# A change to a kernel

A Trainium2 kernel in Tile for eight cores. Each change is traced through the code before it is run; then its result is given, and at the end why.

## The inputs

From the reference program:

~~~python
kernel_name = 'mk_seq_postln_d1_jaxref_r8_1ad984'
~~~

The reference program's inputs, by name, type and shape, before any split over the cores:

~~~text
L0_attn_x: bfloat16 [8, 512, 256]
L0_attn_Wq: bfloat16 [256, 256]
L0_attn_Wk: bfloat16 [64, 256]
L0_attn_Wv: bfloat16 [64, 256]
L0_attn_Wo: bfloat16 [256, 256]
L0_ffn_w_gate: bfloat16 [256, 1024]
L0_ffn_w_up: bfloat16 [256, 1024]
L0_ffn_w_down: bfloat16 [1024, 256]
~~~

## The kernel

This version passes the check below.

~~~python
import numpy as np
import ml_dtypes
import concourse.bass as bass
import concourse.tile as tile
from concourse import mybir
BF = mybir.dt.bfloat16
F32 = mybir.dt.float32
A = mybir.AluOpType
F = mybir.ActivationFunctionType
SCALE = 8.0 ** -0.5
EPS = 1e-5
S, D, H, G = 512, 256, 32, 8
SETS = [(0, 0), (0, 1), (0, 2), (1, 0), (1, 1), (1, 2), (2, 0), (2, 1)]
BLOCKS = [(0, 128), (128, 128), (256, 128), (384, 128)]
def input_shard_spec():
    return {"L0_attn_x": (("core_a", "core_b", "hbm"), None, None)}
def _consts():
    ident = np.eye(128, dtype=np.float32)
    pq = np.zeros((128, 256), np.float32)
    for i in range(3):
        for r in range(4):
            for d in range(8):
                rho, col = 32 * i + 8 * r + d, 32 * r + 8 * i + d
                pq[rho, col] = 1.0
                e, sgn = (d - 4, 1.0) if d >= 4 else (d + 4, -1.0)
                pq[32 * i + 8 * r + e, 128 + col] = sgn
    pkv = np.zeros((128, 192), np.float32)
    for g in range(G):
        for d in range(8):
            c = 8 * g + d
            pkv[c, c] = 1.0
            e, sgn = (d - 4, 1.0) if d >= 4 else (d + 4, -1.0)
            pkv[8 * g + e, 64 + c] = sgn
            pkv[64 + c, 128 + c] = 1.0
    sel = np.zeros((128, 8, 128), np.float32)
    ones = np.zeros((128, 24), np.float32)
    par_of = (np.arange(128) // 32) % 2
    ones[:, 16] = par_of == 0
    ones[:, 17] = par_of == 1
    for s, (t, i) in enumerate(SETS):
        for r in range(4):
            for d in range(8):
                sel[8 * s + d, s, 32 * r + 8 * i + d] = 1.0
            ones[32 * r + 24 + i, 2 * s + r % 2] = 1.0
            ones[32 * r + 27 + i, 2 * s + r % 2] = 1.0
    inv = 1.0 / 10000.0 ** (np.arange(0, 8, 2, dtype=np.float32) / 8)
    fr = np.einsum("i,j->ij", np.arange(S, dtype=np.float32), inv.astype(np.float32))
    emb = np.concatenate([fr, fr], -1)
    cos = np.tile(np.cos(emb).T, (16, 1))
    sin = np.tile(np.sin(emb).T, (16, 1))
    parts = [ident, pq, pkv, ones, cos, sin, sel.reshape(128, 1024)]
    return [p.astype(np.float32) for p in parts]
def kernel(tc, ins, outs):
    nc = tc.nc
    out = outs[0]
    x = ins["L0_attn_x"]
    ident, pq, pkv, ones, cos, sin, sel = _consts()
    bf = ml_dtypes.bfloat16
    c_early = nc.inline_tensor(np.concatenate([ident, pq, pkv, ones], 1).astype(bf), name="c_early")
    c_trig = nc.inline_tensor(np.concatenate([cos, sin], 1).astype(bf), name="c_trig")
    c_sel = nc.inline_tensor(sel[:64].astype(bf), name="c_sel")
    NE = 128 + 256 + 192 + 24
    import contextlib
    with contextlib.ExitStack() as es:
        cp = es.enter_context(tc.tile_pool(name="const", bufs=1))
        wp = es.enter_context(tc.tile_pool(name="work", bufs=2))
        pp = es.enter_context(tc.tile_pool(name="probs", bufs=4))
        ce = cp.tile([128, NE], BF, name="ce")
        trig = cp.tile([128, 2, S], BF, name="trig")
        selt = cp.tile([64, 8, 128], BF, name="selt")
        xs = cp.tile([128, 4, D], BF, name="xs")
        wq = cp.tile([96, 3, D], BF, name="wq")
        wkv = cp.tile([128, D], BF, name="wkv")
        wo = cp.tile([128, 2, D], BF, name="wo")
        wg = cp.tile([128, 2, 1024], BF, name="wg")
        wu = cp.tile([128, 2, 1024], BF, name="wu")
        wd = cp.tile([128, 2, 4, D], BF, name="wd")
        nc.sync.dma_start(out=xs[:], in_=x[0, :, :].rearrange("(t p) d -> p t d", p=128))
        nc.scalar.dma_start(out=ce[:], in_=c_early[:, :])
        nc.gpsimd.dma_start(out=wkv[:64, :], in_=ins["L0_attn_Wk"][:, :])
        nc.gpsimd.dma_start(out=wkv[64:, :], in_=ins["L0_attn_Wv"][:, :])
        nc.sync.dma_start(out=wq[:, 0:2, :], in_=ins["L0_attn_Wq"][0:192, :].rearrange("(t p) d -> p t d", p=96))
        nc.sync.dma_start(out=wq[:64, 2, :], in_=ins["L0_attn_Wq"][192:256, :])
        nc.scalar.dma_start(out=trig[:], in_=c_trig[:, :].rearrange("p (a s) -> p a s", a=2))
        nc.gpsimd.dma_start(out=selt[:], in_=c_sel[:, :].rearrange("p (a s) -> p a s", a=8))
        nc.sync.dma_start(out=wo[:], in_=ins["L0_attn_Wo"][:, :].rearrange("(t p) d -> p t d", p=128))
        nc.sync.dma_start(out=wg[:], in_=ins["L0_ffn_w_gate"][:, :].rearrange("(t p) i -> p t i", p=128))
        nc.sync.dma_start(out=wu[:], in_=ins["L0_ffn_w_up"][:, :].rearrange("(t p) i -> p t i", p=128))
        nc.sync.dma_start(out=wd[:], in_=ins["L0_ffn_w_down"][:, :].rearrange("(h j r) n -> j h r n", h=2, r=4))
        idt = ce[:, 0:128]
        pqt = ce[:, 128:384]
        pkvt = ce[:, 384:576]
        onesf = cp.tile([128, 24], F32, name="onesf")
        nc.vector.tensor_copy(onesf[:], ce[:, 576:600])
        mhalf = cp.tile([128, 1], F32, name="mhalf")
        nc.gpsimd.memset(mhalf[:], -0.5)
        xT = cp.tile([128, 2, S], BF, name="xT")
        wqT = cp.tile([128, 2, 3, 256], BF, name="wqT")
        wkvT = cp.tile([128, 2, 192], BF, name="wkvT")
        woT = cp.tile([128, 2, D], BF, name="woT")
        QT = cp.tile([128, 3, S], BF, name="QT")
        KR = cp.tile([64, S], BF, name="KR")
        KF = cp.tile([128, 8, S], BF, name="KF")
        KP = [[cp.tile([128, S], BF, name="KP%d_%d" % (i, j)) for j in range(2)] for i in range(8)]
        V = cp.tile([128, 4, G, 9], BF, name="V")
        nc.gpsimd.memset(V[:, :, :, 8:9], 1.0)
        with tc.tile_pool(name="ps0", bufs=4, space=bass.MemoryType.PSUM) as ps0:
            for kt in range(2):
                pt = ps0.tile([128, S], BF, name="pt", tag="ps")
                for tt in range(4):
                    nc.tensor.transpose(pt[:, tt * 128:(tt + 1) * 128], xs[:, tt, kt * 128:(kt + 1) * 128], idt)
                if kt == 0:
                    nc.vector.tensor_copy(xT[:, kt, :], pt[:])
                else:
                    nc.scalar.copy(xT[:, kt, :], pt[:])
            for kt in range(2):
                pw = ps0.tile([128, 192], F32, name="pw", tag="ps")
                nc.tensor.matmul(pw[:], wkv[:, kt * 128:(kt + 1) * 128], pkvt, start=True, stop=True)
                nc.vector.tensor_copy(wkvT[:, kt, :], pw[:])
            for t in range(3):
                n = 96 if t < 2 else 64
                pw = ps0.tile([128, 2, 256], F32, name="pwq", tag="ps")
                for kt in range(2):
                    nc.tensor.matmul(pw[:, kt, :], wq[:n, t, kt * 128:(kt + 1) * 128], pqt[:n, :], start=True, stop=True)
                nc.scalar.copy(wqT[:, :, t, :], pw[:])
            def rope(dst, np_, lhs_a, lhs_r):
                pa = ps0.tile([128, S], F32, name="pa", tag="ps")
                pr = ps0.tile([128, S], F32, name="pr", tag="ps")
                for kt in range(2):
                    nc.tensor.matmul(pa[:np_, :], lhs_a(kt), xT[:, kt, :], start=kt == 0, stop=kt == 1)
                for kt in range(2):
                    nc.tensor.matmul(pr[:np_, :], lhs_r(kt), xT[:, kt, :], start=kt == 0, stop=kt == 1)
                ta = wp.tile([128, S], F32, name="ta")
                tb = wp.tile([128, S], F32, name="tb")
                nc.vector.tensor_tensor(ta[:np_, :], pa[:np_, :], trig[:np_, 0, :], op=A.mult)
                nc.vector.tensor_tensor(tb[:np_, :], pr[:np_, :], trig[:np_, 1, :], op=A.mult)
                nc.vector.tensor_tensor(dst, ta[:np_, :], tb[:np_, :], op=A.add)
            rope(KR[:, :], 64, lambda kt: wkvT[:, kt, 0:64], lambda kt: wkvT[:, kt, 64:128])
            def build_kp(s):
                pk = ps0.tile([128, S], F32, name="pk", tag="ps")
                nc.tensor.matmul(pk[:], selt[:, s, :], KR[:], start=True, stop=True)
                nc.scalar.copy(KF[:, s, :], pk[:])
                for par in range(2):
                    eng = nc.vector if s == 0 else nc.gpsimd
                    eng.tensor_scalar(KP[s][par][:], KF[:, s, :], onesf[:, 16 + par:17 + par], onesf[:, 2 * s + par:2 * s + par + 1], op0=A.mult, op1=A.add)
            for t in range(3):
                rope(QT[:, t, :], 128, lambda kt: wqT[:, kt, t, 0:128], lambda kt: wqT[:, kt, t, 128:256])
                if t == 0:
                    build_kp(0)
                    build_kp(1)
                    build_kp(2)
                    for kt in range(4):
                        pv = ps0.tile([128, 64], F32, name="pv", tag="ps")
                        for k2 in range(2):
                            nc.tensor.matmul(pv[:], xT[:, k2, kt * 128:(kt + 1) * 128], wkvT[:, k2, 128:192], start=k2 == 0, stop=k2 == 1)
                        nc.vector.tensor_copy(V[:, kt, :, 0:8], pv[:].rearrange("p (g d) -> p g d", g=G))
            for s in range(3, 8):
                build_kp(s)
            for kt in range(2):
                pt = ps0.tile([128, D], BF, name="pto", tag="ps")
                for ot in range(2):
                    nc.tensor.transpose(pt[:, ot * 128:(ot + 1) * 128], wo[:, ot, kt * 128:(kt + 1) * 128], idt)
                nc.vector.tensor_copy(woT[:, kt, :], pt[:])
        psS = es.enter_context(tc.tile_pool(name="psS", bufs=2, space=bass.MemoryType.PSUM))
        psM = es.enter_context(tc.tile_pool(name="psM", bufs=2, space=bass.MemoryType.PSUM))
        psF = es.enter_context(tc.tile_pool(name="psF", bufs=1, space=bass.MemoryType.PSUM))
        def scores_exp(b0, bn, heads):
            nh = len(heads)
            sc = psS.tile([128, 1024], F32, name="sc")
            scv = sc[:].rearrange("p (h k q) -> p h k q", h=nh, k=4)
            half = nh // 2
            for kt in range(4):
                for j in range(half):
                    for jj in (j, j + half):
                        s, r = divmod(heads[jj], 4)
                        p = 64 * (r // 2)
                        nc.tensor.matmul(scv[:, jj, kt, :], KP[s][r % 2][p:p + 64, kt * 128:(kt + 1) * 128],
                                         QT[p:p + 64, SETS[s][0], b0:b0 + bn], start=True, stop=True)
            pr = pp.tile([128, 1024], BF, name="pr")
            nc.scalar.activation(pr[:], sc[:], F.Exp, scale=SCALE)
            return pr[:].rearrange("p (h k q) -> p h k q", h=nh, k=4)
        def av(o, pr, heads, bn):
            for j, h in enumerate(heads):
                for kt in range(4):
                    nc.tensor.matmul(o[:bn, h, :], pr[:, j, kt, :], V[:, kt, h // 4, :], start=kt == 0, stop=kt == 3)
        def layernorm(dst, y, bn):
            st = wp.tile([128, 6], F32, name="st")
            mv = wp.tile([128, 2], F32, name="mv")
            ve = wp.tile([128, 1], F32, name="ve")
            rs = wp.tile([128, 1], F32, name="rs")
            nc.vector.bn_stats(st[:bn, :], y)
            nc.vector.bn_aggr(mv[:bn, :], st[:bn, :])
            nc.vector.tensor_scalar(ve[:bn, :], mv[:bn, 1:2], EPS, None, op0=A.add)
            nc.gpsimd.tensor_tensor(rs[:bn, :], ve[:bn, :], mhalf[:bn, :], op=A.pow)
            nc.vector.tensor_scalar(dst, y, mv[:bn, 0:1], rs[:bn, :], op0=A.subtract, op1=A.mult)
        def post(bi, o):
            b0, bn = BLOCKS[bi]
            last = bi == len(BLOCKS) - 1
            def gap(n=1):
                if not last:
                    for _ in range(n):
                        yield
            rd = wp.tile([128, H], F32, name="rd")
            on = wp.tile([128, H, 8], BF, name="on")
            nc.vector.reciprocal(rd[:bn, :], o[:bn, :, 8])
            nc.vector.tensor_tensor(on[:bn], o[:bn, :, 0:8], rd[:bn, :].unsqueeze(2).to_broadcast([bn, H, 8]), op=A.mult)
            yield from gap(2)
            onf = on[:].rearrange("p h d -> p (h d)")
            pt = psM.tile([128, 2, 128], BF, name="pt2", tag="om")
            for kt in range(2):
                nc.tensor.transpose(pt[:, kt, :bn], onf[:bn, kt * 128:(kt + 1) * 128], idt[:bn, :bn])
            oT = wp.tile([128, 2, 128], BF, name="oT")
            nc.vector.tensor_copy(oT[:, :, :bn], pt[:, :, :bn])
            yield from gap()
            pw = psM.tile([128, D], F32, name="pwo", tag="om")
            for kt in range(2):
                nc.tensor.matmul(pw[:bn, :], oT[:, kt, :bn], woT[:, kt, :], start=kt == 0, stop=kt == 1)
            y = wp.tile([128, D], F32, name="y")
            tt, p0 = divmod(b0, 128)
            nc.vector.tensor_tensor(y[:bn, :], pw[:bn, :], xs[p0:p0 + bn, tt, :], op=A.add)
            x1 = wp.tile([128, D], BF, name="x1", bufs=3)
            layernorm(x1[:bn, :], y[:bn, :], bn)
            yield from gap(3)
            pt = psM.tile([128, 2, 128], BF, name="pt3", tag="om")
            for kt in range(2):
                nc.tensor.transpose(pt[:, kt, :bn], x1[:bn, kt * 128:(kt + 1) * 128], idt[:bn, :bn])
            x1T = wp.tile([128, 2, 128], BF, name="x1T")
            nc.vector.tensor_copy(x1T[:, :, :bn], pt[:, :, :bn])
            yield from gap()
            hs = []
            def up_half(pool_tile, w, hf, r0):
                for r in (r0, r0 + 1):
                    for kt in range(2):
                        nc.tensor.matmul(pool_tile[:, r, :bn], w[:, kt, bass.ds(hf * 512 + r, 128, step=4)], x1T[:, kt, :bn], start=kt == 0, stop=kt == 1)
            for hf in range(2):
                pg = psF.tile([128, 4, 128], F32, name="pg", tag="g")
                up_half(pg, wg, hf, 0)
                yield from gap()
                up_half(pg, wg, hf, 2)
                yield from gap()
                th = wp.tile([128, 4, 128], F32, name="th")
                nc.scalar.activation(th[:, :, :bn], pg[:, :, :bn], F.Tanh, scale=0.5)
                pu = psF.tile([128, 4, 128], F32, name="pu", tag="u")
                up_half(pu, wu, hf, 0)
                yield from gap()
                up_half(pu, wu, hf, 2)
                g1 = wp.tile([128, 4, 128], F32, name="g1")
                h = wp.tile([128, 4, 128], F32, name="h")
                nc.vector.scalar_tensor_tensor(g1[:, :, :bn], th[:, :, :bn], 1.0, pg[:, :, :bn], op0=A.add, op1=A.mult)
                nc.vector.tensor_tensor(h[:, :, :bn], g1[:, :, :bn], pu[:, :, :bn], op=A.mult)
                yield from gap()
                a = wp.tile([128, 4, 128], F32, name="a")
                nc.vector.tensor_scalar(a[:, :, :bn].bitcast(mybir.dt.int32), h[:, :, :bn].bitcast(mybir.dt.int32), 0x7FFFFFFF, None, op0=A.bitwise_and)
                mx = wp.tile([128, 2, 128], F32, name="mx")
                mn = wp.tile([128, 2, 128], F32, name="mn")
                av_ = a[:].rearrange("p (u v) q -> p u v q", v=2)
                nc.vector.tensor_tensor(mx[:, :, :bn], av_[:, :, 0, :bn], av_[:, :, 1, :bn], op=A.max)
                nc.vector.tensor_tensor(mn[:, :, :bn], av_[:, :, 0, :bn], av_[:, :, 1, :bn], op=A.min)
                lo = wp.tile([128, 128], F32, name="lo")
                hi = wp.tile([128, 128], F32, name="hi")
                th2 = wp.tile([128, 128], F32, name="th2")
                nc.vector.tensor_tensor(lo[:, :bn], mx[:, 0, :bn], mx[:, 1, :bn], op=A.min)
                nc.vector.tensor_tensor(hi[:, :bn], mn[:, 0, :bn], mn[:, 1, :bn], op=A.max)
                nc.vector.tensor_tensor(th2[:, :bn], lo[:, :bn], hi[:, :bn], op=A.max)
                mk = wp.tile([128, 4, 128], BF, name="mk")
                nc.vector.tensor_tensor(mk[:, :, :bn], a[:, :, :bn], th2[:, :bn].unsqueeze(1).to_broadcast([128, 4, bn]), op=A.is_ge)
                hh = wp.tile([128, 4, 128], BF, name="hh", tag="hh", bufs=3)
                nc.gpsimd.tensor_tensor(hh[:, :, :bn], mk[:, :, :bn], h[:, :, :bn], op=A.mult)
                hs.append(hh)
            yield from gap(4)
            pd = psF.tile([128, D], F32, name="pd", tag="g")
            for hf in range(2):
                for r in range(4):
                    nc.tensor.matmul(pd[:bn, :], hs[hf][:, r, :bn], wd[:, hf, r, :], start=hf == 0 and r == 0, stop=hf == 1 and r == 3)
                    if r % 2:
                        yield from gap()
            y2 = wp.tile([128, D], F32, name="y2")
            nc.vector.scalar_tensor_tensor(y2[:bn, :], pd[:bn, :], 0.5, x1[:bn, :], op0=A.mult, op1=A.add)
            ob = wp.tile([128, D], BF, name="ob", tag="ob%d" % bi, bufs=1)
            every = cp.tile([128, 8, D], BF, name="every%d" % bi)
            layernorm(ob[:bn, :], y2[:bn, :], bn)
            with tc.collective(replica_groups=[list(range(8))], shared_outs=[every[:]], sems=1) as cc:
                (recv,) = cc.sems
                cc.remote_dma_broadcast_einops(every[:], ob[:], remote_sem=recv, repeat="R p f -> S p R f")
                cc.wait_inc(recv, 16, acquire=[every[:]])
            nc.sync.dma_start(out=out[:, b0:b0 + bn, :].rearrange("r p f -> p r f"), in_=every[:bn])
            yield
        chunks = []
        for bi, (b0, bn) in enumerate(BLOCKS):
            if bn == 128:
                hl = [[4 * s + par, 4 * s + par + 2] for s in range(8) for par in range(2)]
            else:
                hl = [[4 * s + r for r in range(4)] for s in range(8)]
            for heads in hl:
                chunks.append((bi, b0, bn, heads, heads is hl[-1]))
        LAG = 2
        os_, prs = {}, {}
        active = []
        def advance():
            for g in list(active):
                if next(g, "end") == "end":
                    active.remove(g)
        def do_av(c):
            bi, b0, bn, heads, last = chunks[c]
            if bi not in os_:
                os_[bi] = psM.tile([128, H, 9], F32, name="o", tag="om")
            av(os_[bi], prs.pop(c), heads, bn)
            if last:
                active.append(post(bi, os_[bi]))
        with tc.manual_schedule(engines={mybir.EngineType.PE, mybir.EngineType.Activation, mybir.EngineType.DVE, mybir.EngineType.Pool}):
            for c, (bi, b0, bn, heads, last) in enumerate(chunks):
                prs[c] = scores_exp(b0, bn, heads)
                if c >= LAG:
                    do_av(c - LAG)
                advance()
            for c in range(len(chunks) - LAG, len(chunks)):
                do_av(c)
            while active:
                advance()
~~~

## The check

Each version is built for the chip and then run in the instruction-level simulator with its race detector on. The run must end, and the outputs must be finite and agree with the reference within bounds. A version can fail by a data race, a semaphore race, a deadlock, NaN or inf, wrong values, a read of memory that it has not written, or a refusal by the build. The simulator fills memory that was never written with NaN and refuses most reads of bytes that still belong to an earlier tile. Tile gives a tile its slot at its first write; tiles of one tag take their slots in the order in which the code first writes them, while other ready work may be reordered; a deadlock over slots is found when the kernel is built.

## Change 1, to the kernel above

~~~diff
--- before.py
+++ after.py
@@ -41,6 +41,7 @@
         for r in range(4):
             for d in range(8):
                 sel[8 * s + d, s, 32 * r + 8 * i + d] = 1.0
+                sel[64 + 8 * s + d, s, 32 * r + 8 * i + d] = 1.0
             ones[32 * r + 24 + i, 2 * s + r % 2] = 1.0
             ones[32 * r + 27 + i, 2 * s + r % 2] = 1.0
     inv = 1.0 / 10000.0 ** (np.arange(0, 8, 2, dtype=np.float32) / 8)
@@ -48,26 +49,36 @@
     emb = np.concatenate([fr, fr], -1)
     cos = np.tile(np.cos(emb).T, (16, 1))
     sin = np.tile(np.sin(emb).T, (16, 1))
-    parts = [ident, pq, pkv, ones, cos, sin, sel.reshape(128, 1024)]
-    return [p.astype(np.float32) for p in parts]
+    kcs = np.concatenate([cos[:64], sin[64:]], 0)
+    return ident, pq, pkv, ones, cos, sin, kcs, sel
 def kernel(tc, ins, outs):
     nc = tc.nc
     out = outs[0]
     x = ins["L0_attn_x"]
-    ident, pq, pkv, ones, cos, sin, sel = _consts()
+    ident, pq, pkv, ones, cos, sin, kcs, sel = _consts()
     bf = ml_dtypes.bfloat16
-    c_early = nc.inline_tensor(np.concatenate([ident, pq, pkv, ones], 1).astype(bf), name="c_early")
-    c_trig = nc.inline_tensor(np.concatenate([cos, sin], 1).astype(bf), name="c_trig")
-    c_sel = nc.inline_tensor(sel[:64].astype(bf), name="c_sel")
-    NE = 128 + 256 + 192 + 24
+    cat = lambda *ps: np.ascontiguousarray(np.concatenate(ps, 1))
+    c_a = nc.inline_tensor(cat(ident, pkv).astype(bf), name="c_a")
+    c_b = nc.inline_tensor(cat(kcs).astype(bf), name="c_b")
+    c_c = nc.inline_tensor(cat(pq, cos[:, :128], sin[:, :128], sel[:, 0, :]).astype(bf), name="c_c")
+    c_d = nc.inline_tensor(cat(cos[:, 128:], sin[:, 128:]).astype(bf), name="c_d")
+    c_e = nc.inline_tensor(np.ascontiguousarray(sel[:, 1:].reshape(128, 896)).astype(bf), name="c_e")
+    c_f = nc.inline_tensor(np.ascontiguousarray(ones), name="c_f")
     import contextlib
     with contextlib.ExitStack() as es:
         cp = es.enter_context(tc.tile_pool(name="const", bufs=1))
         wp = es.enter_context(tc.tile_pool(name="work", bufs=2))
         pp = es.enter_context(tc.tile_pool(name="probs", bufs=4))
-        ce = cp.tile([128, NE], BF, name="ce")
-        trig = cp.tile([128, 2, S], BF, name="trig")
-        selt = cp.tile([64, 8, 128], BF, name="selt")
+        psS = es.enter_context(tc.tile_pool(name="psS", bufs=2, space=bass.MemoryType.PSUM))
+        psM = es.enter_context(tc.tile_pool(name="psM", bufs=2, space=bass.MemoryType.PSUM))
+        psF = es.enter_context(tc.tile_pool(name="psF", bufs=1, space=bass.MemoryType.PSUM))
+        es.enter_context(tc.manual_schedule(engines={mybir.EngineType.PE, mybir.EngineType.Activation, mybir.EngineType.DVE, mybir.EngineType.Pool}))
+        ca = cp.tile([128, 320], BF, name="ca")
+        kcst = cp.tile([128, S], BF, name="kcst")
+        cc_ = cp.tile([128, 640], BF, name="cc_")
+        trig = cp.tile([128, 2, 384], BF, name="trig")
+        selt = cp.tile([128, 7, 128], BF, name="selt")
+        onesf = cp.tile([128, 24], F32, name="onesf")
         xs = cp.tile([128, 4, D], BF, name="xs")
         wq = cp.tile([96, 3, D], BF, name="wq")
         wkv = cp.tile([128, D], BF, name="wkv")
@@ -75,114 +86,172 @@
         wg = cp.tile([128, 2, 1024], BF, name="wg")
         wu = cp.tile([128, 2, 1024], BF, name="wu")
         wd = cp.tile([128, 2, 4, D], BF, name="wd")
-        nc.sync.dma_start(out=xs[:], in_=x[0, :, :].rearrange("(t p) d -> p t d", p=128))
-        nc.scalar.dma_start(out=ce[:], in_=c_early[:, :])
-        nc.gpsimd.dma_start(out=wkv[:64, :], in_=ins["L0_attn_Wk"][:, :])
-        nc.gpsimd.dma_start(out=wkv[64:, :], in_=ins["L0_attn_Wv"][:, :])
+        xv = x[0, :, :].rearrange("(t p) d -> p t d", p=128)
+        nc.scalar.dma_start(out=ca[:], in_=c_a[:, :])
+        nc.sync.dma_start(out=wkv[:64, :], in_=ins["L0_attn_Wk"][:, :])
+        nc.sync.dma_start(out=wkv[64:, :], in_=ins["L0_attn_Wv"][:, :])
+        nc.scalar.dma_start(out=xs[:, 0:2, :], in_=xv[:, 0:2, :])
+        nc.sync.dma_start(out=xs[:, 2:4, :], in_=xv[:, 2:4, :])
+        nc.scalar.dma_start(out=kcst[:], in_=c_b[:, :])
         nc.sync.dma_start(out=wq[:, 0:2, :], in_=ins["L0_attn_Wq"][0:192, :].rearrange("(t p) d -> p t d", p=96))
+        nc.sync.dma_start(out=cc_[:], in_=c_c[:, :])
+        nc.sync.dma_start(out=onesf[:], in_=c_f[:, :])
         nc.sync.dma_start(out=wq[:64, 2, :], in_=ins["L0_attn_Wq"][192:256, :])
-        nc.scalar.dma_start(out=trig[:], in_=c_trig[:, :].rearrange("p (a s) -> p a s", a=2))
-        nc.gpsimd.dma_start(out=selt[:], in_=c_sel[:, :].rearrange("p (a s) -> p a s", a=8))
+        nc.sync.dma_start(out=selt[:], in_=c_e[:, :].rearrange("p (a s) -> p a s", a=7))
+        nc.sync.dma_start(out=trig[:], in_=c_d[:, :].rearrange("p (a s) -> p a s", a=2))
         nc.sync.dma_start(out=wo[:], in_=ins["L0_attn_Wo"][:, :].rearrange("(t p) d -> p t d", p=128))
         nc.sync.dma_start(out=wg[:], in_=ins["L0_ffn_w_gate"][:, :].rearrange("(t p) i -> p t i", p=128))
         nc.sync.dma_start(out=wu[:], in_=ins["L0_ffn_w_up"][:, :].rearrange("(t p) i -> p t i", p=128))
         nc.sync.dma_start(out=wd[:], in_=ins["L0_ffn_w_down"][:, :].rearrange("(h j r) n -> j h r n", h=2, r=4))
-        idt = ce[:, 0:128]
-        pqt = ce[:, 128:384]
-        pkvt = ce[:, 384:576]
-        onesf = cp.tile([128, 24], F32, name="onesf")
-        nc.vector.tensor_copy(onesf[:], ce[:, 576:600])
+        idt = ca[:, 0:128]
+        pkvt = ca[:, 128:320]
+        pqt = cc_[:, 0:256]
+        trig0 = cc_[:, 256:512].rearrange("p (a s) -> p a s", a=2)
+        sel0 = cc_[:, 512:640]
+        zero = cp.tile([128, 512], BF, name="zero")
+        nc.vector.memset(zero[:], 0.0)
         mhalf = cp.tile([128, 1], F32, name="mhalf")
         nc.gpsimd.memset(mhalf[:], -0.5)
         xT = cp.tile([128, 2, S], BF, name="xT")
-        wqT = cp.tile([128, 2, 3, 256], BF, name="wqT")
+        wqT = cp.tile([128, 3, 2, 256], BF, name="wqT")
         wkvT = cp.tile([128, 2, 192], BF, name="wkvT")
         woT = cp.tile([128, 2, D], BF, name="woT")
         QT = cp.tile([128, 3, S], BF, name="QT")
-        KR = cp.tile([64, S], BF, name="KR")
+        KR = cp.tile([128, S], BF, name="KR")
         KF = cp.tile([128, 8, S], BF, name="KF")
         KP = [[cp.tile([128, S], BF, name="KP%d_%d" % (i, j)) for j in range(2)] for i in range(8)]
         V = cp.tile([128, 4, G, 9], BF, name="V")
         nc.gpsimd.memset(V[:, :, :, 8:9], 1.0)
-        with tc.tile_pool(name="ps0", bufs=4, space=bass.MemoryType.PSUM) as ps0:
-            for kt in range(2):
-                pt = ps0.tile([128, S], BF, name="pt", tag="ps")
-                for tt in range(4):
-                    nc.tensor.transpose(pt[:, tt * 128:(tt + 1) * 128], xs[:, tt, kt * 128:(kt + 1) * 128], idt)
-                if kt == 0:
-                    nc.vector.tensor_copy(xT[:, kt, :], pt[:])
-                else:
-                    nc.scalar.copy(xT[:, kt, :], pt[:])
-            for kt in range(2):
-                pw = ps0.tile([128, 192], F32, name="pw", tag="ps")
-                nc.tensor.matmul(pw[:], wkv[:, kt * 128:(kt + 1) * 128], pkvt, start=True, stop=True)
-                nc.vector.tensor_copy(wkvT[:, kt, :], pw[:])
+        work = [0.0]
+        def mm(o_, l_, r_, start, stop):
+            nc.tensor.matmul(o_, l_, r_, start=start, stop=stop)
+            n = 1
+            for k in r_.shape[1:]:
+                n *= k
+            work[0] += n * l_.shape[0] / 128.0
+        def tr(o_, i_, id_):
+            nc.tensor.transpose(o_, i_, id_)
+            work[0] += i_.shape[1] * i_.shape[0] / 128.0
+        def warm(dst, n):
+            nc.tensor.matmul(dst, zero[:, 0:128], zero[:, 0:n], start=True, stop=True)
+            work[0] += n
+        du = psF.tile([128, 512], F32, name="du", tag="u")
+        for _ in range(6):
+            warm(du[:], 512)
+        pkw = psF.tile([128, 2, 192], F32, name="pkw", tag="g")
+        for kt in range(2):
+            mm(pkw[:, kt, :], wkv[:, kt * 128:(kt + 1) * 128], pkvt, True, True)
+        nc.vector.tensor_copy(wkvT[:], pkw[:])
+        pt = [psM.tile([128, 2, 256], BF, name="ptx", tag="om") for _ in range(2)]
+        for hf in range(2):
+            for tt in range(2):
+                for kt in range(2):
+                    tr(pt[hf][:, kt, tt * 128:(tt + 1) * 128], xs[:, 2 * hf + tt, kt * 128:(kt + 1) * 128], idt)
+        nc.vector.tensor_copy(xT[:, :, 0:256], pt[0][:])
+        nc.scalar.copy(xT[:, :, 256:512], pt[1][:])
+        scA = psS.tile([128, 1024], F32, name="sc")
+        scB = psS.tile([128, 1024], F32, name="sc")
+        def wq_t(t, dst):
+            n = 96 if t < 2 else 64
+            for kt in range(2):
+                mm(dst[:, kt * 256:(kt + 1) * 256], wq[:n, t, kt * 128:(kt + 1) * 128], pqt[:n, :], True, True)
+        def q_mm(t, c0, cn, da, dr):
+            for o_, lo in ((da, 0), (dr, 128)):
+                for kt in range(2):
+                    mm(o_, wqT[:, t, kt, lo:lo + 128], xT[:, kt, c0:c0 + cn], kt == 0, kt == 1)
+        def q_rope(dst, pa, pr, shape, cos_, sin_):
+            ta = wp.tile([128, 384], BF, name="ta")
+            tb = wp.tile([128, 384], BF, name="tb")
+            n = 1
+            for k in shape:
+                n *= k
+            va, vb = ta[:, 0:n], tb[:, 0:n]
+            if len(shape) == 2:
+                va, vb = (v.rearrange("p (t q) -> p t q", t=shape[0]) for v in (va, vb))
+            nc.vector.tensor_tensor(va, pa, cos_, op=A.mult)
+            nc.vector.tensor_tensor(vb, pr, sin_, op=A.mult)
+            nc.vector.tensor_tensor(dst, va, vb, op=A.add)
+        pka = psF.tile([128, 512], F32, name="pka", tag="g")
+        for hf in range(2):
+            for kt in range(2):
+                mm(pka[:, hf * 256:(hf + 1) * 256], wkvT[:, kt, 0:128], xT[:, kt, hf * 256:(hf + 1) * 256], kt == 0, kt == 1)
+        for hf in range(2):
+            cs = slice(hf * 256, (hf + 1) * 256)
+            nc.vector.tensor_tensor(KR[:, cs], pka[:, cs], kcst[:, cs], op=A.mult)
+        wq_t(0, scA[:, 0:512])
+        nc.scalar.copy(wqT[:, 0].rearrange("p k c -> p (k c)"), scA[:, 0:512])
+        pk = psF.tile([128, 512], F32, name="pk", tag="u")
+        mm(pk[:], sel0, KR[:], True, True)
+        q_mm(0, 0, 128, scB[:, 0:128], scB[:, 128:256])
+        nc.scalar.activation(KP[0][0][:], pk[:], F.Identity, scale=onesf[:, 16:17], bias=onesf[:, 0:1])
+        q_rope(QT[:, 0, 0:128], scB[:, 0:128], scB[:, 128:256], (128,), trig0[:, 0, :], trig0[:, 1, :])
+        nc.vector.tensor_scalar(KP[0][1][:], pk[:], onesf[:, 17:18], onesf[:, 1:2], op0=A.mult, op1=A.add)
+        def setup_rest():
+            def kp_set(s, tag, engs):
+                pk = psF.tile([128, 512], F32, name="pk", tag=tag)
+                mm(pk[:], selt[:, s - 1, :], KR[:], True, True)
+                nc.vector.tensor_copy(KF[:, s, :], pk[:])
+                for par in range(2):
+                    engs[par].tensor_scalar(KP[s][par][:], KF[:, s, :], onesf[:, 16 + par:17 + par], onesf[:, 2 * s + par:2 * s + par + 1], op0=A.mult, op1=A.add)
+            kp_set(1, "g", (nc.vector, nc.vector))
+            pv = psM.tile([128, 4, 64], F32, name="pv", tag="om")
+            for kt in range(4):
+                for k2 in range(2):
+                    mm(pv[:, kt, :], xT[:, k2, kt * 128:(kt + 1) * 128], wkvT[:, k2, 128:192], k2 == 0, k2 == 1)
+            nc.vector.tensor_copy(V[:, :, :, 0:8], pv[:].rearrange("p k (g d) -> p k g d", g=G))
+            yield
+            kp_set(2, "u", (nc.vector, nc.gpsimd))
+            yield
+            for t in (1, 2):
+                pw = psF.tile([128, 512], F32, name="pwq", tag="gu"[t - 1])
+                wq_t(t, pw)
+                nc.vector.tensor_copy(wqT[:, t].rearrange("p k c -> p (k c)"), pw[:])
+            yield
+            pa = psF.tile([128, 2, 128], F32, name="pa", tag="g")
+            pr = psF.tile([128, 2, 128], F32, name="pr", tag="u")
+            for t in (1, 2):
+                q_mm(t, 0, 128, pa[:, t - 1, :], pr[:, t - 1, :])
+            q_rope(QT[:, 1:3, 0:128], pa[:], pr[:], (2, 128), *(trig0[:, k:k + 1, :].to_broadcast([128, 2, 128]) for k in range(2)))
+            yield
+            kp_set(3, "g", (nc.gpsimd, nc.gpsimd))
+            yield
+            kp_set(4, "u", (nc.gpsimd, nc.gpsimd))
+            yield
             for t in range(3):
-                n = 96 if t < 2 else 64
-                pw = ps0.tile([128, 2, 256], F32, name="pwq", tag="ps")
-                for kt in range(2):
-                    nc.tensor.matmul(pw[:, kt, :], wq[:n, t, kt * 128:(kt + 1) * 128], pqt[:n, :], start=True, stop=True)
-                nc.scalar.copy(wqT[:, :, t, :], pw[:])
-            def rope(dst, np_, lhs_a, lhs_r):
-                pa = ps0.tile([128, S], F32, name="pa", tag="ps")
-                pr = ps0.tile([128, S], F32, name="pr", tag="ps")
-                for kt in range(2):
-                    nc.tensor.matmul(pa[:np_, :], lhs_a(kt), xT[:, kt, :], start=kt == 0, stop=kt == 1)
-                for kt in range(2):
-                    nc.tensor.matmul(pr[:np_, :], lhs_r(kt), xT[:, kt, :], start=kt == 0, stop=kt == 1)
-                ta = wp.tile([128, S], F32, name="ta")
-                tb = wp.tile([128, S], F32, name="tb")
-                nc.vector.tensor_tensor(ta[:np_, :], pa[:np_, :], trig[:np_, 0, :], op=A.mult)
-                nc.vector.tensor_tensor(tb[:np_, :], pr[:np_, :], trig[:np_, 1, :], op=A.mult)
-                nc.vector.tensor_tensor(dst, ta[:np_, :], tb[:np_, :], op=A.add)
-            rope(KR[:, :], 64, lambda kt: wkvT[:, kt, 0:64], lambda kt: wkvT[:, kt, 64:128])
-            def build_kp(s):
-                pk = ps0.tile([128, S], F32, name="pk", tag="ps")
-                nc.tensor.matmul(pk[:], selt[:, s, :], KR[:], start=True, stop=True)
-                nc.scalar.copy(KF[:, s, :], pk[:])
-                for par in range(2):
-                    eng = nc.vector if s == 0 else nc.gpsimd
-                    eng.tensor_scalar(KP[s][par][:], KF[:, s, :], onesf[:, 16 + par:17 + par], onesf[:, 2 * s + par:2 * s + par + 1], op0=A.mult, op1=A.add)
-            for t in range(3):
-                rope(QT[:, t, :], 128, lambda kt: wqT[:, kt, t, 0:128], lambda kt: wqT[:, kt, t, 128:256])
-                if t == 0:
-                    build_kp(0)
-                    build_kp(1)
-                    build_kp(2)
-                    for kt in range(4):
-                        pv = ps0.tile([128, 64], F32, name="pv", tag="ps")
-                        for k2 in range(2):
-                            nc.tensor.matmul(pv[:], xT[:, k2, kt * 128:(kt + 1) * 128], wkvT[:, k2, 128:192], start=k2 == 0, stop=k2 == 1)
-                        nc.vector.tensor_copy(V[:, kt, :, 0:8], pv[:].rearrange("p (g d) -> p g d", g=G))
-            for s in range(3, 8):
-                build_kp(s)
-            for kt in range(2):
-                pt = ps0.tile([128, D], BF, name="pto", tag="ps")
+                pa = psF.tile([128, 384], F32, name="pa", tag="g")
+                pr = psF.tile([128, 384], F32, name="pr", tag="u")
+                q_mm(t, 128, 384, pa[:], pr[:])
+                q_rope(QT[:, t, 128:512], pa[:], pr[:], (384,), trig[:, 0, :], trig[:, 1, :])
+                yield
+                yield
+                kp_set(5 + t, "gug"[t], (nc.gpsimd, nc.gpsimd))
+                yield
+            pt = psM.tile([128, 2, D], BF, name="pto", tag="om")
+            for kt in range(2):
                 for ot in range(2):
-                    nc.tensor.transpose(pt[:, ot * 128:(ot + 1) * 128], wo[:, ot, kt * 128:(kt + 1) * 128], idt)
-                nc.vector.tensor_copy(woT[:, kt, :], pt[:])
-        psS = es.enter_context(tc.tile_pool(name="psS", bufs=2, space=bass.MemoryType.PSUM))
-        psM = es.enter_context(tc.tile_pool(name="psM", bufs=2, space=bass.MemoryType.PSUM))
-        psF = es.enter_context(tc.tile_pool(name="psF", bufs=1, space=bass.MemoryType.PSUM))
-        def scores_exp(b0, bn, heads):
+                    tr(pt[:, kt, ot * 128:(ot + 1) * 128], wo[:, ot, kt * 128:(kt + 1) * 128], idt)
+            nc.vector.tensor_copy(woT[:], pt[:])
+        def scores_exp(b0, bn, heads, pad):
             nh = len(heads)
             sc = psS.tile([128, 1024], F32, name="sc")
             scv = sc[:].rearrange("p (h k q) -> p h k q", h=nh, k=4)
             half = nh // 2
+            if pad > 0:
+                warm(sc[:, 0:pad], pad)
             for kt in range(4):
                 for j in range(half):
                     for jj in (j, j + half):
                         s, r = divmod(heads[jj], 4)
                         p = 64 * (r // 2)
-                        nc.tensor.matmul(scv[:, jj, kt, :], KP[s][r % 2][p:p + 64, kt * 128:(kt + 1) * 128],
-                                         QT[p:p + 64, SETS[s][0], b0:b0 + bn], start=True, stop=True)
+                        mm(scv[:, jj, kt, :], KP[s][r % 2][p:p + 64, kt * 128:(kt + 1) * 128],
+                           QT[p:p + 64, SETS[s][0], b0:b0 + bn], True, True)
             pr = pp.tile([128, 1024], BF, name="pr")
             nc.scalar.activation(pr[:], sc[:], F.Exp, scale=SCALE)
             return pr[:].rearrange("p (h k q) -> p h k q", h=nh, k=4)
         def av(o, pr, heads, bn):
             for j, h in enumerate(heads):
                 for kt in range(4):
-                    nc.tensor.matmul(o[:bn, h, :], pr[:, j, kt, :], V[:, kt, h // 4, :], start=kt == 0, stop=kt == 3)
+                    mm(o[:bn, h, :], pr[:, j, kt, :], V[:, kt, h // 4, :], kt == 0, kt == 3)
         def layernorm(dst, y, bn):
             st = wp.tile([128, 6], F32, name="st")
             mv = wp.tile([128, 2], F32, name="mv")
@@ -208,13 +277,13 @@
             onf = on[:].rearrange("p h d -> p (h d)")
             pt = psM.tile([128, 2, 128], BF, name="pt2", tag="om")
             for kt in range(2):
-                nc.tensor.transpose(pt[:, kt, :bn], onf[:bn, kt * 128:(kt + 1) * 128], idt[:bn, :bn])
+                tr(pt[:, kt, :bn], onf[:bn, kt * 128:(kt + 1) * 128], idt[:bn, :bn])
             oT = wp.tile([128, 2, 128], BF, name="oT")
             nc.vector.tensor_copy(oT[:, :, :bn], pt[:, :, :bn])
             yield from gap()
             pw = psM.tile([128, D], F32, name="pwo", tag="om")
             for kt in range(2):
-                nc.tensor.matmul(pw[:bn, :], oT[:, kt, :bn], woT[:, kt, :], start=kt == 0, stop=kt == 1)
+                mm(pw[:bn, :], oT[:, kt, :bn], woT[:, kt, :], kt == 0, kt == 1)
             y = wp.tile([128, D], F32, name="y")
             tt, p0 = divmod(b0, 128)
             nc.vector.tensor_tensor(y[:bn, :], pw[:bn, :], xs[p0:p0 + bn, tt, :], op=A.add)
@@ -223,7 +292,7 @@
             yield from gap(3)
             pt = psM.tile([128, 2, 128], BF, name="pt3", tag="om")
             for kt in range(2):
-                nc.tensor.transpose(pt[:, kt, :bn], x1[:bn, kt * 128:(kt + 1) * 128], idt[:bn, :bn])
+                tr(pt[:, kt, :bn], x1[:bn, kt * 128:(kt + 1) * 128], idt[:bn, :bn])
             x1T = wp.tile([128, 2, 128], BF, name="x1T")
             nc.vector.tensor_copy(x1T[:, :, :bn], pt[:, :, :bn])
             yield from gap()
@@ -231,7 +300,7 @@
             def up_half(pool_tile, w, hf, r0):
                 for r in (r0, r0 + 1):
                     for kt in range(2):
-                        nc.tensor.matmul(pool_tile[:, r, :bn], w[:, kt, bass.ds(hf * 512 + r, 128, step=4)], x1T[:, kt, :bn], start=kt == 0, stop=kt == 1)
+                        mm(pool_tile[:, r, :bn], w[:, kt, bass.ds(hf * 512 + r, 128, step=4)], x1T[:, kt, :bn], kt == 0, kt == 1)
             for hf in range(2):
                 pg = psF.tile([128, 4, 128], F32, name="pg", tag="g")
                 up_half(pg, wg, hf, 0)
@@ -271,7 +340,7 @@
             pd = psF.tile([128, D], F32, name="pd", tag="g")
             for hf in range(2):
                 for r in range(4):
-                    nc.tensor.matmul(pd[:bn, :], hs[hf][:, r, :bn], wd[:, hf, r, :], start=hf == 0 and r == 0, stop=hf == 1 and r == 3)
+                    mm(pd[:bn, :], hs[hf][:, r, :bn], wd[:, hf, r, :], hf == 0 and r == 0, hf == 1 and r == 3)
                     if r % 2:
                         yield from gap()
             y2 = wp.tile([128, D], F32, name="y2")
@@ -295,7 +364,7 @@
                 chunks.append((bi, b0, bn, heads, heads is hl[-1]))
         LAG = 2
         os_, prs = {}, {}
-        active = []
+        active = [setup_rest()]
         def advance():
             for g in list(active):
                 if next(g, "end") == "end":
@@ -307,13 +376,14 @@
             av(os_[bi], prs.pop(c), heads, bn)
             if last:
                 active.append(post(bi, os_[bi]))
-        with tc.manual_schedule(engines={mybir.EngineType.PE, mybir.EngineType.Activation, mybir.EngineType.DVE, mybir.EngineType.Pool}):
-            for c, (bi, b0, bn, heads, last) in enumerate(chunks):
-                prs[c] = scores_exp(b0, bn, heads)
-                if c >= LAG:
-                    do_av(c - LAG)
-                advance()
-            for c in range(len(chunks) - LAG, len(chunks)):
-                do_av(c)
-            while active:
-                advance()
+        for c, (bi, b0, bn, heads, last) in enumerate(chunks):
+            pad = 0 if c == 0 else int(min(512, max(0, 900 - work[0])))
+            work[0] = 0.0
+            prs[c] = scores_exp(b0, bn, heads, pad)
+            if c >= LAG:
+                do_av(c - LAG)
+            advance()
+        for c in range(len(chunks) - LAG, len(chunks)):
+            do_av(c)
+        while active:
+            advance()
~~~

### Trace

1. Hunks in order.
- `sel[64 + 8 * s + d, ...] = 1.0`: the selector gets a second half of rows.
- `_consts` returns a tuple with `kcs`; constants are regrouped as c_a to c_f.
- psS, psM, psF and `manual_schedule` open at the top; ps0 goes. New tiles: `ca`, `kcst`, `cc_`, `trig` [128,2,384], `selt` [128,7,128], `onesf` by DMA.
- DMA queues are reshuffled.
- KR becomes [128,S], wqT is relaid, and helpers `mm`, `tr`, `warm` appear.
- The prologue uses `du`, `pkw`, `ptx`, `scA`, `scB`, `pka`, `pk` on tags u, g, om, sc.
- `setup_rest()` becomes a generator holding kp_set(1) to kp_set(7), V, the other Q pieces and woT.
- `scores_exp` takes `pad`; post uses the helpers.
- `active = [setup_rest()]`; the chunk loop runs under the outer schedule.

2. Is the PSUM total legal? psS holds two tiles of 1024 fp32, 4 KiB each, so 4 banks. psM holds 2 banks, and psF has tags g and u with bufs=1, so 2 banks. That is 8 of 8. Do `scA` and `scB` open new tags? The KP tiles of the passing code sit in a bufs=1 pool, are all live together and differ only by `name=`, so the tag follows the name; both use `name="sc"`. The total holds.

3. Does the K rope survive the change? `wkvT[:, kt, 0:128]` puts K in output partitions 0-63 and the signed rotation in 64-127. `kcst` holds cos in rows 0-63 and sin in rows 64-127. `KR[:, cs]` therefore holds K·cos and rot·sin, and the doubled `sel` adds them through the 128-row contraction. sel0 is `sel[:, 0, :]`, and `selt[:, s - 1, :]` matches `sel[:, 1:]`. The values agree.

4. Accumulation groups in pka: hf=0 runs kt 0 and 1 on columns 0:256, then hf=1 starts on 256:512 of the same bank. The second start clears bits, but the first group has already ended. The Trainium skill's PSUM page says only bits are cleared and data stays. The same holds for scB and for `pv[:, kt, :]`, whose groups run one after another.

5. Operand legality. `KP[0][0]` comes from a ScalarE activation with pointer scale and bias from `onesf`, fp32 [128,1], which is legal. The DVE reads `pk` in PSUM with two fp32 pointer scalars. Pool reads only KF in SBUF and never PSUM. `onesf` is filled by the c_f DMA, `ones` being np.float32. `trig0` covers columns 0:128 and `trig` covers 128:512 with width 384, which matches `q_mm(t, 128, 384, ...)`. `ta[:, 0:256]` for shape (2,128) fits in 384.

6. The pad: `min(512, max(0, 900 - work[0]))` is at most 512 fp32, one bank, starting at column 0 of sc. It is followed by `start=True` matmuls on every column, so the zeros are overwritten before Exp reads.

7. Now the order of the generator against the chunk loop. For BLOCKS with bn=128, `hl` lists `[4*s+par, 4*s+par+2]` for s in 0..7 and par in 0..1, so chunk c of block 0 uses s = c // 2 and reads `KP[s][c % 2]`. The loop body emits `prs[c] = scores_exp(...)` first, then do_av, then `advance()`, which resumes `setup_rest` once per c. The resumes are as follows.
- c=0: kp_set(1), pv, V. c=1: kp_set(2). c=2: `wq_t` for t=1 and 2, with the `yield` after the loop. c=3: QT[:, 1:3, 0:128].
- c=4: kp_set(3). c=5: kp_set(4).
- t=0: c=6 runs the q piece; c=7 goes from the first `yield` to the second and does nothing; c=8: kp_set(5).
- t=1: c=9, c=10, and c=11: kp_set(6).
- t=2: c=12, c=13, and c=14: kp_set(7).
- c=15: pto and woT.

8. Is each set written before it is read? First uses are at c = 2s.
- s=1: c=2 against 0. s=2: c=4 against 1. s=3: c=6 against 4.
- s=4: c=8 against 5. s=5: c=10 against 8. s=6: c=12 against 11, just in time.
- s=7: first use at c=14, while kp_set(7) is emitted in the `advance()` of c=14, after `scores_exp` of that chunk.

At c=14, heads are [28, 30]; `divmod(28, 4)` is (7, 0), and the matmul takes `KP[7][0][0:64, ...]`, then rows 64:128 for head 30.

9. Could anything else write KP[7][0] earlier? `KP[0][0]` and `KP[0][1]` are written in the prologue; every other KP is written only in `kp_set`. No memset covers KP. The only other calls to `next` are inside `advance()`, which runs once per chunk, and `list(active)` holds the generator once. Could a dependency move the write ahead of the read? The write is traced after the read, so a write-after-read order is the one recorded; PE is also among the engines held to program order. The matmul at c=14 therefore reads a tile with no earlier write. At c=15, `KP[7][1]` has been written by then.

10. Remaining places. QT: s=3 first reads t=1 at c=6, written at c=3; columns 128:512 of t=0, 1, 2 are emitted at c=6, 9 and 12, before c=16. V is written at c=0 and first read by do_av(0) at c=2. woT is emitted at c=15; post(0) starts when do_av(15) runs at c=17. On tag om, first writes go ptx, ptx, pv, o, pto; o of block 0 holds one slot from c=2 and pto takes the other at c=15, free after pv's copy. Tags g and u alternate, with each tile's readers emitted before the next one's writer, so no slot cycle appears.

11. Weighing. One fault stands, and it holds on every schedule: the scores of chunk 14 read `KP[7][0]` one resume before `kp_set(7, ...)` writes it. The bytes lie in a bufs=1 constant pool under their own name, and have never been written. The tile also has no slot at that read, so a refusal while building is possible, though it would be about the same unwritten read. NaN in outputs would be the later symptom. The forecast is a read of unwritten memory.

Verdict before the run: it reads memory that it has not written, or goes out of bounds (chance of passing: 4 in 100).

### Result

The version read memory that it had not written, or went out of bounds.

~~~text
concourse.bass_interp.WorkerFailure: Worker process crashed during simulation: 1 (exit code 1), 2 (exit code 1), 3 (exit code 1), 4 (exit code 1), 5 (exit code 1), 6 (exit code 1), 7 (exit code 1), 8 (exit code 1)
Worker 1 raised RuntimeError: Attempt to read data for sbuf tensor KP7_0_168 (id: 42) accessed memory that's uninitialized
(The other workers' errors are in this exception's `raised`, and on stderr.)
~~~

## Trying a fix

Steps 8 and 9 found this fault: `KP7_0_168` in the message is `KP[7][0]`, read by chunk 14 one resume before `kp_set(7)`. The repair must emit that set before the scores of chunk 14. Dropping the empty `yield` supplies this and also widens the thin margin of set 6.

~~~diff
--- before.py
+++ after.py
@@ -224,5 +224,4 @@
                 q_rope(QT[:, t, 128:512], pa[:], pr[:], (384,), trig[:, 0, :], trig[:, 1, :])
                 yield
-                yield
                 kp_set(5 + t, "gug"[t], (nc.gpsimd, nc.gpsimd))
                 yield
~~~

The loop over t now takes two resumes: sets 5, 6 and 7 are emitted at c=7, 9 and 11, before their reads at c=10, 12 and 14. The QT pieces come at c=6, 8 and 10, and pto at c=12. No tile is added and the order on tags g, u and om is unchanged, so no slot cycle is expected. The remaining risk is a value error or race in the later blocks, hidden by the early stop. Chance of passing: 91 in 100.

The patched version passed the check.

The run confirms that `kp_set(7, ...)` at c=11 precedes the read of chunk 14, and that the value error, race and slot cycle named as risks did not appear in the check; the patched version was not run on a chip. The patch cures the fault. It gives up the idle resume between each Q piece and its key set. Another place is the order inside the loop: `kp_set(5 + t, ...)` could come before the Q piece, whose columns 128:512 are first read at c=16.

## Why change 1 failed

The deciding rule, that a plain matmul may not read never-written memory, comes from the message and the stated check. In the passing kernel every `build_kp(s)` stood before the chunk loop, so every key set was written before any chunk could read it. A chip would be harmed: by the code, those matmuls precede the write, so block 0's heads 28 and 30 would use leftover SBUF bytes (not run).

The trace in hindsight. The forecast was right. Steps 7 and 8 decided it by counting resumes, and step 9 by finding no other writer; recounted, these hold. Step 10's "Tags g and u alternate" is false as worded: `pkw` and `pka` both take g in turn, `kp_set(5)` on g is followed by `pa` on g, and `pr` on u by `kp_set(6)` on u; its conclusion rests on the readers being emitted before the next writer. Step 5's "Pool reads only KF" leaves out `onesf`, `ve`, `mhalf`, `mk` and `h`, which are all in SBUF too. The simulation was reached, so the doubts of step 2 (the PSUM total), step 10 (a slot cycle) and step 11 ("a refusal while building is possible") are settled for the failing version. The trace named no second fault, and the patched version showed none in the check.

To carry over. When setup is moved into a generator resumed once per loop trip, count every `yield`, empty ones included, and compare each tile's write trip with its first read, noting whether the read is emitted before the resume in the same trip.
